# A change to a kernel

A Trainium2 kernel in raw Bass. Each change is traced through the code before it is run; then its result is given, and at the end why.

## The inputs

From the reference program:

~~~python
kernel_name = 'mk_prb_d1_jaxref_r4_bb6ff9'
~~~

The reference program's inputs, by name, type and shape:

~~~text
L0_attn_x: float32 [8, 512, 256]
L0_attn_Wq: float32 [256, 256]
L0_attn_bq: float32 [256]
L0_attn_Wk: float32 [256, 256]
L0_attn_bk: float32 [256]
L0_attn_Wv: float32 [256, 256]
L0_attn_bv: float32 [256]
L0_attn_Wo: float32 [256, 256]
L0_attn_bo: float32 [256]
L0_attn_Aq: float32 [8, 256]
L0_attn_Bq: float32 [256, 8]
L0_attn_Av: float32 [8, 256]
L0_attn_Bv: float32 [256, 8]
L0_ffn_router_w: float32 [256, 8]
L0_ffn_router_b: float32 [8]
L0_ffn_we_gate: float32 [8, 256, 256]
L0_ffn_we_up: float32 [8, 256, 256]
L0_ffn_we_down: float32 [8, 256, 256]
~~~

## The kernel

This version passes the check below. Parts that the changes do not touch are left out, as marked.

~~~python
from contextlib import ExitStack
import concourse.bass as bass
from concourse import mybir
P = 128
ALU = mybir.AluOpType
ACT = mybir.ActivationFunctionType
X = mybir.AxisListType.X
F32 = mybir.dt.float32
F32R = mybir.dt.float32r
I32 = mybir.dt.int32
U32 = mybir.dt.uint32
B, T, C = 8, 512, 256
H, D, R = 16, 16, 8
E = 8
NTOK = B * T
TT = T // P
CC = C // P
G = 4
HG = H // G
UNITS = B * G
NS = HG * TT
STEPS = 2 * TT
EPS = 1e-5
LORA_SCALE = 4.0
ZROW = 96
KROWS = 98
REG_TILES = NTOK // P + 1
REG = REG_TILES * P
SLOT_TILES = 2 * NTOK // P + E
SPARE_TILES = E
ROWS = E * REG + SPARE_TILES * P
C_ID, C_TRI, C_ONE = 0, P, 2 * P
C_IOTA = 3 * P
C_BASE = C_IOTA + TT * E
C_THR = C_BASE + TT * E
C_LOW = C_THR + E * 32
C_P = C_LOW + E * E
C_PAD = C_P + 1
C_END = C_PAD + E
PLAN = {
# ... lines 41 to 45 left out
EPI = ["OT", "NT0", "NT1", "WO0", "WO1", "WO2", "WO3"]
LAST_BATCH = {"NT0", "NT1", "WO0", "WO1", "WO2", "WO3"}
KINDS = {"first": 0, "mid": 1, "last": B - 1}
def uses(kind, g, i):
    out = []
    for name in PLAN.get((g, i), []):
        if kind == "first" and (name in LAST_BATCH or (name == "OT" and g == 0)):
            continue
        if kind == "last" and name == "MT" and g == G - 1:
            continue
        out.append(name)
    return out
def listed(kind):
    return [(g, n) for g in range(G) for i in range(STEPS) for n in uses(kind, g, i)]
N_FIRST, N_MID, N_LAST = len(listed("first")), len(listed("mid")), len(listed("last"))
def misc_before(b, kind, g, name):
    if kind == "start":
        return 0
    if kind == "first":
        return 1 + listed("first").index((g, name))
    if kind == "mid":
        return (b - 1) * N_MID + (1 + N_FIRST + listed("mid").index((g, name)))
    before_last = 1 + N_FIRST + (B - 2) * N_MID
    if kind == "last":
        return before_last + listed("last").index((g, name))
    return before_last + N_LAST + EPI.index(name)
def lora_attention_moe(nc, x, wqT, wkT, wvT, woT, bq, bk, bv, bo, aq, bqT, av, bvT, rw, rb, wg, wu, wd, cst, out):
    qk_scr = nc.dram_tensor("qk_scr", [2, H, 2, D, NTOK], F32).ap()
    v_scr = nc.dram_tensor("v_scr", [NTOK, C], F32).ap()
    xg_scr = nc.dram_tensor("xg_scr", [ROWS, C], F32).ap()
    yg_scr = nc.dram_tensor("yg_scr", [SLOT_TILES * P, C], F32).ap()
    tab_scr = nc.dram_tensor("tab_scr", [P, 2], I32).ap()
    ctx = ExitStack()
    with ctx:
        def sb(name, shape, dt=F32):
            return ctx.enter_context(nc.sbuf_tensor(name, shape, dt))
        def sem(name):
            return ctx.enter_context(nc.semaphore(name))
        def sems(*names):
            return [sem(n) for n in names]
# ... lines 86 to 97 left out
        wd_hi = sb("wd_hi", [P, E, CC, C], F32R)
# ... lines 99 to 115 left out
        both = sb("both", [P, TT, E])
        before = sb("before", [P, TT, E])
# ... lines 118 to 136 left out
        low = sb("low", [P, E, E])
        ends = sb("ends", [P, E])
        past = sb("past", [P, E])
        pastn = sb("pastn", [P, E])
        t_e, t_s, t_o = (sb(n, [P, 1]) for n in ("t_e", "t_s", "t_o"))
        tab_f = sb("tab_f", [P, 2])
        tab_i = sb("tab_i", [P, 2], I32)
        tab_row = sb("tab_row", [1, 2 * P], I32)
        pad_f = sb("pad_f", [P, E])
        pad_i = sb("pad_i", [P, E], I32)
        zero_rows = sb("zero_rows", [P, C])
        stack = sb("stack", [P, G, 2, HG * T], F32R)
        v_st = sb("v_st", [P, TT, C])
        v_aug = sb("v_aug", [P, G, TT, HG, 32])
        with nc.sbuf_tensor("wd_lo", [P, E, CC, C], F32R) as wd_lo:
            pass
        probs = sb("probs", [P, 2, HG * T])
        wgu_lo = stack[:, 2:4, :, :].rearrange("p g a n -> p (g a n)").rearrange("p (e k n) -> p e k n", e=E, k=CC)
        staged = v_aug[:, :, :, :, :].rearrange("p g t h d -> p (g t h d)")
        staged_gu = staged[:, 0:CC * 2 * C].rearrange("p (k n) -> p k n", k=CC)
        staged_d = staged[:, CC * 2 * C:CC * 3 * C].rearrange("p (k n) -> p k n", k=CC)
        nmax = sb("nmax", [P, 2, NS])
        nmax_hi = sb("nmax_hi", [NS, P], F32R)
        nmax_lo = sb("nmax_lo", [NS, P], F32R)
        o_sb = work[:, 0:T]
        on = work[:, T:T + TT * C].rearrange("p (t c) -> p t c", t=TT)
        onT = work[:, T + TT * C:T + TT * C + CC * T].rearrange("p (k n) -> p k n", k=CC)
        res = work[:, 5 * T:5 * T + TT * C].rearrange("p (t c) -> p t c", t=TT)
        yb = work[:, 5 * T + TT * C:5 * T + 3 * TT * C].rearrange("p (k c) -> p k c", k=2 * TT)
        rden = sb("rden", [P, TT, HG, 1])
        pos_g = sb("pos_g", [P, 2 * TT], I32)
        w_g = sb("w_g", [P, 2 * TT])
        def tiles_at(start, n, width):
            return work[:, start:start + n * width].rearrange("p (s c) -> p s c", s=n)
        xg = tiles_at(0, 4, C)
        th, hg, hid = tiles_at(4 * C, 2, C), tiles_at(6 * C, 2, C), tiles_at(8 * C, 2, C)
        yt = tiles_at(10 * C, 2, C)
        xgT = qk_hi[:, :, :].rearrange("p s (l n) -> p s l n", l=2)
        hidT = qk_lo[:, :, :].rearrange("p s (l n) -> p s l n", l=2)
        ident, tri, ones = (consts[:, c:c + P] for c in (C_ID, C_TRI, C_ONE))
        iota_e = consts[:, C_IOTA:C_IOTA + TT * E].rearrange("p (t e) -> p t e", t=TT)
        base_e = consts[:, C_BASE:C_BASE + TT * E].rearrange("p (t e) -> p t e", t=TT)
        s_ps = ctx.enter_context(nc.psum_tensor("s_ps", [P, 4, T], F32))
        st_ps = ctx.enter_context(nc.psum_tensor("st_ps", [P, 2, T], F32))
        o_ps = ctx.enter_context(nc.psum_tensor("o_ps", [P, T], F32))
        misc = ctx.enter_context(nc.psum_tensor("misc", [P, T], F32))
        p_ps, a_xt_ps, v_ps = s_ps[:, 0:2, :], s_ps[:, 2:4, :], st_ps
        rt_ps, rk_ps = o_ps, misc
        prep_ps = [misc, o_ps, p_ps[:, 0, :], p_ps[:, 1, :]]
        gu_ps, dn_ps, xt_ps, ht_ps = s_ps[:, 0:2, :], s_ps[:, 2:4, :], st_ps, [o_ps, misc]
        epi_banks = {"OT": misc, "NT0": s_ps[:, 0, :], "NT1": s_ps[:, 1, :], "WO0": s_ps[:, 2, :], "WO1": s_ps[:, 3, :],
                     "WO2": st_ps[:, 0, :], "WO3": st_ps[:, 1, :]}
        def bank_of(kind, name):
            return epi_banks[name] if kind == "epi" else misc
        w_in, staged_in, whi_done, wlo_done = sems("w_in", "staged_in", "whi_done", "wlo_done")
        settled, bvw, setup = sems("settled", "bvw", "setup")
        prep_full, prep_done = sems("prep_full", "prep_done")
        x_ld = sems("x_ld0", "x_ld1")
        ln_chain, guessed, newton_chain, rstd_done, ln_done = sems("ln_chain", "guessed", "newton_chain", "rstd_done", "ln_done")
        axt_full, xnT_done, qk_full, hi_done, lo_done = sems("axt_full", "xnT_done", "qk_full", "hi_done", "lo_done")
        qk_out = sems("qk_out0", "qk_out1")
        v_full, v_copied, v_out = sems("v_full", "v_copied", "v_out")
        rt_full, logits_done, route_chain, route_ready = sems("rt_full", "logits_done", "route_chain", "route_ready")
        rk_full, row_done, rank_chain, egap_done, pos_ready = sems("rk_full", "row_done", "rank_chain", "egap_done", "pos_ready")
        scattered, ct_full = sems("scattered", "ct_full")
        tab_chain, tab_ready, tab_out, tab_in, rows_ready = sems("tab_chain", "tab_ready", "tab_out", "tab_in", "rows_ready")
        halves_set, zeroed, pad_out, spare_out = sems("halves_set", "zeroed", "pad_out", "spare_out")
        xg_in = [sem(f"xg_in{s}") for s in range(4)]
        y_out = sems("y_out0", "y_out1")
        first_rows_in, rows_in, ones_in, xlo_done, hlo_done = sems("first_rows_in", "rows_in", "ones_in", "xlo_done", "hlo_done")
        xt_full, xgT_done, gu_full, th_done, hg_chain, h_done = sems("xt_full", "xgT_done", "gu_full", "th_done", "hg_chain", "h_done")
        ht_full, hT_done, dn_full, y_done = sems("ht_full", "hT_done", "dn_full", "y_done")
        misc_full, misc_free = sems("misc_full", "misc_free")
        stack_in = [sem(f"stack_in{g}") for g in range(G)]
        max_in = [sem(f"max_in{g}") for g in range(G)]
        s_full, max_done, st_full, exp_done = sems("s_full", "max_done", "st_full", "exp_done")
        av_done, vst_in, vaug_done, osb_ready = sems("av_done", "vst_in", "vaug_done", "osb_ready")
        mt_chain, ot_chain = sems("mt_chain", "ot_chain")
        posg_done, wg_done, yb_in, comb_chain, comb_done = sems("posg_done", "wg_done", "yb_in", "comb_chain", "comb_done")
        res_in, res_out = sems("res_in", "res_out")
        N_W = 15
        LO_SLOTS = (2, 3)
        STACK_DMAS = 5
        SETUPS = 2
        NEWTON = 3
        LN_LINKS, NEWTON_LINKS = TT + 4, 4 * NEWTON
        ROUTE_LINKS, RANK_LINKS = 10, 5
        COMB_LINKS = 3
        TABLE_LINKS = 13
        block = ctx.enter_context(nc.Block())
        def chain(eng, signal, start):
            n = [0]
            def link(ins):
                n[0] += 1
                ins.then_inc(signal, 1)
                eng.wait_ge(signal, start + n[0])
            return link, n
        def settle(eng):
            eng.sem_inc(settled, 1)
        def wait_if(eng, signal, value):
            if not isinstance(value, int) or value > 0:
                eng.wait_ge(signal, value)
        def projections(eng, body):
            body(0, 0, 3)
            with eng.Fori(0, (B - 4) // 2) as i:
                body(2 * i + 1, 1, 3)
                body(2 * i + 2, 0, 3)
            for a in range(B - 3, B):
                body(a, a % 2, min(3, B - 1 - a))
        def zero_pads(eng, experts):
            eng.wait_ge(zeroed, 1)
            eng.wait_ge(tab_ready, 1)
            rows = [eng.value_load(pad_i[0:1, e:e + 1], min_val=e * REG, max_val=e * REG + NTOK) for e in experts]
            for row in rows:
                eng.dma_start(xg_scr[bass.ds(row, P), :], zero_rows[:, :]).then_inc(pad_out, 16)
        def slot_tiles(eng, step):
            for s in (-2, -1, 0, 1):
                step(s, s // 2, s)
            turns = (SLOT_TILES - 4) // 8
            with eng.Fori(0, turns) as i:
                for c in range(2, 10):
                    step(8 * i + c, 4 * i + c // 2, c)
            for s in range(8 * turns + 2, SLOT_TILES + 1):
                step(s, s // 2, s)
        def batches(eng, body):
            body(0, "first")
            with eng.Fori(1, B - 1) as b:
                body(b, "mid")
            body(B - 1, "last")
        def rows_of(dram, a):
            return dram[bass.ds(a * T, T), :].rearrange("(t p) c -> p t c", p=P)
        @block.sync
        def _(sp):
            def load_x(a, s):
                sp.dma_start(x_in[:, s, :, :], rows_of(x, a)).then_inc(x_ld[s], 16)
            def store_qk(a, m):
                sp.wait_ge(lo_done, 4 * a + (m + 1))
                settle(sp)
                for part, src in ((0, qk_hi), (1, qk_lo)):
                    sp.dma_start(qk_scr[m % 2, 8 * (m // 2):8 * (m // 2) + 8, part, :, bass.ds(a * T, T)],
                                 src[:, m % 2, :].bitcast(F32)).then_inc(qk_out[m % 2], 16)
            def load_stack(a, g):
                cols, hs = bass.ds(a * T, T), slice(HG * g, HG * g + HG)
                q_pair = qk_scr[0, hs, :, :, cols].rearrange("h l d n -> (l d) h n")
                k_pair = qk_scr[1, hs, :, :, cols].rearrange("h l d n -> (l d) h n")
                k_hi, k_lo = (qk_scr[1, hs, p, :, cols].rearrange("h d n -> d h n") for p in (0, 1))
                for row, j, src in ((0, 0, q_pair), (32, 0, q_pair), (0, 1, k_pair), (32, 1, k_lo), (48, 1, k_hi)):
                    dst = stack[row:row + src.shape[0], g, j, :].bitcast(F32).rearrange("p (h n) -> p h n", h=HG)
                    sp.dma_start(dst, src).then_inc(stack_in[g], 16)
            def load_max(b, g, freed):
                sp.wait_ge(misc_free, freed)
                for row, src in ((ZROW, nmax_hi), (ZROW + 1, nmax_lo)):
                    sp.dma_start(stack[row:row + 1, g, 0, :].bitcast(F32).rearrange("p (r q) -> p r q", r=NS),
                                 src[:, :].bitcast(F32)).then_inc(max_in[g], 16)
# ... lines 291 to 304 left out
            def expert_weights(e):
                wait_if(sp, wlo_done, e)
                settle(sp)
                for src, dst in ((wg, staged_gu[:, :, 0:C]), (wu, staged_gu[:, :, C:2 * C]), (wd, staged_d)):
                    sp.dma_start(dst, src[bass.ds(e, 1), :, :].rearrange("e (k p) n -> p (e k) n", p=P)).then_inc(staged_in, 16)
            def fixed_rows(g, signal):
                for rows, j in ((slice(64, ZROW), slice(0, 2)), (slice(ZROW, KROWS), slice(1, 2))):
                    sp.dma_start(stack[rows, g, j, :].bitcast(F32), stack[rows, 0, j, :].bitcast(F32)).then_inc(signal, 16)
            def load_table():
                sp.wait_ge(tab_ready, 1)
                sp.dma_start(tab_scr, tab_i[:, :]).then_inc(tab_out, 16)
                zero_pads(sp, range(E // 2))
                sp.wait_ge(tab_out, 16)
                sp.dma_start(tab_row[:, :], tab_scr.rearrange("(o p) c -> o (p c)", o=1)).then_inc(tab_in, 16)
# ... lines 319 to 343 left out
            def load_v(b):
                wait_if(sp, vaug_done, G * b)
                if not isinstance(b, int):
                    settle(sp)
                sp.dma_start(v_st[:, :, :], rows_of(v_scr, b)).then_inc(vst_in, 16)
            def load_xg(s, c):
                n = sp.value_load(tab_row[0:1, bass.ds(2 * s, 1)], min_val=0, max_val=ROWS // P - 1)
                wait_if(sp, xt_full, s - 3)
                sp.dma_start(xg[:, c % 4, :], xg_t[bass.ds(n, 1), :, :].rearrange("o p c -> (o p) c")).then_inc(xg_in[c % 4], 16)
            def expert_step(s, half, c):
                if c == -2:
                    for k in range(3):
                        load_xg(k, k)
                if c + 5 < SLOT_TILES:
                    load_xg(s + 5, c + 5)
                if c == -2:
                    sp.wait_ge(v_out, 16 * B)
                    for q in range(2):
                        sp.wait_ge(qk_out[q], 64 * B)
                    load_max(0, 0, 1)
                    fixed_rows(1, first_rows_in)
                    load_stack(0, 1)
                    load_v(0)
                if c >= 1:
                    sp.wait_ge(y_done, s)
                    sp.dma_start(yg_scr[bass.ds(P * s - P, P), :], yt[:, (c - 1) % 2, :]).then_inc(y_out[(c - 1) % 2], 16)
            slot_tiles(sp, expert_step)
            def load_res(d):
                wait_if(sp, res_out, 16 * d)
                if not isinstance(d, int):
                    settle(sp)
                sp.dma_start(res, rows_of(x, d)).then_inc(res_in, 16)
            def store_out(d, freed):
                sp.wait_ge(misc_free, freed)
                if not isinstance(d, int):
                    settle(sp)
                sp.dma_start(rows_of(out, d), res).then_inc(res_out, 16)
            sp.wait_ge(gu_full, SLOT_TILES)
            for g in LO_SLOTS:
                fixed_rows(g, rows_in)
                load_stack(0, g)
            sp.wait_ge(dn_full, SLOT_TILES)
            for s in range(2):
                sp.wait_ge(y_out[s], 16 * (SLOT_TILES // 2))
            def attention(b, kind):
                if kind != "first":
                    sp.wait_ge(st_full, NS * G * b)
                    settle(sp)
                    load_stack(b, 3)
                else:
                    load_res(0)
                def max_of_next(g):
                    load_max(b if g < 3 else b + 1, (g + 1) % G, misc_before(b, kind, g, "MT") + 1)
                def next_stack(g):
                    sp.wait_ge(st_full, NS * G * b + NS * (g + 1))
                    settle(sp)
                    load_stack(b + 1, g)
                max_of_next(0)
                if kind != "last":
                    load_v(b + 1)
                    next_stack(0)
                max_of_next(1)
                if kind != "last":
                    next_stack(1)
                if kind != "first":
                    store_out(b - 1, misc_before(b, kind, 1, "WO3") + 1)
                max_of_next(2)
                if kind != "last":
                    next_stack(2)
                    if kind != "first":
                        load_res(b)
                    max_of_next(3)
                elif kind != "first":
                    load_res(b)
            batches(sp, attention)
            for t in range(TT):
                sp.wait_ge(misc_free, misc_before(0, "epi", 0, f"WO{t}") + 1)
                sp.dma_start(out[(B - 1) * T + P * t:(B - 1) * T + P * t + P, :], res[:, t, :]).then_inc(res_out, 16)
            sp.wait_ge(res_out, 16 * (B - 1 + TT))
        @block.tensor
        def _(pe):
            pe.wait_ge(w_in, 16 * N_W)
            for k, (lo_a, lo_b) in enumerate(((aq_s, bqT_s), (av_s, bvT_s))):
                for c in range(CC):
                    last = pe.matmul(prep_ps[k][:, C * c:C * c + C], lo_a[:, P * c:P * c + P], lo_b[:, :], start=True, stop=True)
                last.then_inc(prep_full, 1)
            pe.matmul(prep_ps[2][:, 0:E], ones[0:1, :], rb_row[:, :], start=True, stop=True).then_inc(prep_full, 1)
            pe.wait_ge(bvw, 1)
            for k in range(CC):
                pe.matmul(prep_ps[3][:, 0:C], bv_wide[:, k, :], wo_s[:, k, :], start=(k == 0), stop=False)
            pe.matmul(prep_ps[3][:, 0:C], ones[0:1, :], bo_row[:, :], start=False, stop=True).then_inc(prep_full, 1)
            def transpose_x(a, s):
                pe.wait_ge(ln_done, TT * a + TT)
                for k in range(CC):
                    wait_if(pe, xnT_done, 2 * a - 1 + k)
                    for t in range(TT):
                        last = pe.transpose(a_xt_ps[:, k, P * t:P * t + P], xn[:, s, t, P * k:P * k + P], ident)
                    last.then_inc(axt_full, 1)
            def ranks(a):
                pe.wait_ge(route_ready, a + 1)
                wait_if(pe, row_done, a)
                pe.matmul(rk_ps[:, 0:TT * E], tri, both[:, :, :].rearrange("p t e -> p (t e)"), start=True, stop=False)
                pe.matmul(rk_ps[:, 0:TT * E], ones, before[:, :, :].rearrange("p t e -> p (t e)"), start=False, stop=True)\
                    .then_inc(rk_full, 1)
            def project(a, s, more):
# ... lines 449 to 463 left out
                for m in range(4):
# ... lines 465 to 469 left out
                    if m == 1:
                        ranks(a)
                        if more == 0:
                            pe.wait_ge(logits_done, B)
                            pe.matmul(rt_ps[:, 0:E], ones, seen[:, :], start=True, stop=True).then_inc(ct_full, 1)
                    if m == 2 and more:
                        transpose_x(a + 1, 1 - s)
            transpose_x(0, 0)
            pe.wait_ge(prep_done, 4)
            projections(pe, project)
            def use(b, kind, g, name):
                bank = bank_of(kind, name)
                after = {"NT1": "NT0", "WO1": "WO0", "WO2": "WO0", "WO3": "WO0"}.get(name, name) if kind == "epi" else name
                wait_if(pe, misc_free, misc_before(b, kind, g, after))
                if name == "MT":
                    u1, par = (0, 0) if kind == "start" else (G * b + g + 1, (g + 1) % 2)
                    pe.wait_ge(max_done, NS * (u1 + 1))
                    last = pe.transpose(bank[0:NS, 0:P], nmax[:, par, :], ident)
                elif name == "OT":
                    w = UNITS - 1 if kind == "epi" else G * b + g - 1
                    pe.wait_ge(osb_ready, w + 1)
                    for t in range(TT):
                        last = pe.transpose(bank[:, P * t:P * t + P], o_sb[:, P * t:P * t + P], ident)
                elif name in ("NT0", "NT1"):
                    k = int(name[2])
                    for t in range(TT):
                        last = pe.transpose(bank[:, P * t:P * t + P], on[:, t, P * k:P * k + P], ident)
                else:
                    t = int(name[2])
                    for k in range(CC):
                        last = pe.matmul(bank[:, 0:C], onT[:, k, P * t:P * t + P], wo_s[:, k, :], start=(k == 0), stop=(k == CC - 1))
                last.then_inc(misc_full, 1)
            def score(v, g, k):
                j, t = k // TT, k % TT
                wait_if(pe, max_done, NS * v + (k - 3))
                pe.matmul(s_ps[:, k % 4, :], stack[0:ZROW, g, 0, T * j + P * t:T * j + P * t + P],
                          stack[0:ZROW, g, 1, T * j:T * j + T], start=True, stop=True).then_inc(s_full, 1)
            pe.wait_ge(row_done, B)
            pe.wait_ge(lo_done, 4 * B)
            pe.wait_ge(v_copied, 2 * B)
            pe.wait_ge(xnT_done, 2 * B)
            pe.wait_ge(stack_in[0], 16 * STACK_DMAS)
            for k in range(NS):
                score(0, 0, k)
            use(0, "start", 0, "MT")
            pe.wait_ge(wlo_done, E)
            pe.wait_ge(tab_in, 16)
            pe.wait_ge(tab_ready, 1)
            pe.wait_ge(max_done, NS)
            pe.wait_ge(misc_free, 1)
            expert_reg = [pe.alloc_register(f"expert_{k}") for k in range(4)]
            def expert_of(c):
                return pe.snap(expert_reg[c % 4], min_val=0, max_val=E - 1)
            def transpose_tile(s, half, c):
                pe.wait_ge(xg_in[c % 4], tile_loads(s, c))
                wait_if(pe, xlo_done, s - 1)
                for k in range(CC):
                    last = pe.transpose(xt_ps[:, c % 2, P * k:P * k + P], xg[:, c % 4, P * k:P * k + P], ident)
                last.then_inc(xt_full, 1)
            def tile_loads(s, c):
                return 16 * (s // 4 + 1) if isinstance(s, int) else 4 * s + (16 - 4 * (c % 4))
            def load_expert(s, c):
                pe.reg_load(expert_reg[c % 4], tab_row[0:1, bass.ds(2 * s + 1, 1)])
            def product(dst, xT, w_hi, w_lo, e, between=None):
                for k in range(CC):
                    if k == CC - 1 and between:
                        between()
                    for l, w in ((0, w_hi), (0, w_lo), (1, w_hi)):
                        last = pe.matmul(dst, xT[:, l, P * k:P * k + P], w[:, bass.ds(e, 1), k, :].rearrange("p o n -> p (o n)"),
                                         start=(k == 0 and w is w_hi and l == 0), stop=(k == CC - 1 and l == 1))
                return last
            def gate_up(s, c):
                e = expert_of(c)
                pe.wait_ge(xlo_done, s + 1)
                wait_if(pe, h_done, s - 1)
                next_expert = (lambda: load_expert(s + 1, c + 1)) if c + 1 < SLOT_TILES else None
                product(gu_ps[:, c % 2, :], xgT[:, c % 2, :, :], wgu_hi, wgu_lo, e, next_expert).then_inc(gu_full, 1)
            def transpose_hidden(s, c):
                pe.wait_ge(h_done, s + 1)
                wait_if(pe, hlo_done, s - 1)
                for k in range(CC):
                    last = pe.transpose(ht_ps[c % 2][:, P * k:P * k + P], hid[:, c % 2, P * k:P * k + P], ident)
                last.then_inc(ht_full, 1)
            def down(s, c):
                e = expert_of(c)
                pe.wait_ge(hlo_done, s + 1)
                wait_if(pe, y_done, s - 1)
                product(dn_ps[:, c % 2, 0:C], hidT[:, c % 2, :, :], wd_hi, wd_lo, e).then_inc(dn_full, 1)
            def expert_step(s, half, c):
                if 0 <= c + 1 < SLOT_TILES:
                    gate_up(s + 1, c + 1)
                if 0 <= c < SLOT_TILES:
                    transpose_hidden(s, c)
                if c + 3 < SLOT_TILES:
                    transpose_tile(s + 3, half, c + 3)
                if c >= 1:
                    down(s - 1, c - 1)
            load_expert(0, 0)
            transpose_tile(0, 0, 0)
            slot_tiles(pe, expert_step)
            def score_t(u, g, n):
                t, j = n // HG, n % HG
                wait_if(pe, exp_done, NS * u + (n - 1))
                pe.matmul(st_ps[:, n % 2, :], stack[0:KROWS, g, 1, T * j + P * t:T * j + P * t + P],
                          stack[0:KROWS, g, 0, T * j:T * j + T], start=True, stop=True).then_inc(st_full, 1)
            def attend(w, g, t, half):
                if t == 0 and half == 0:
                    pe.wait_ge(vaug_done, w + 1)
                    wait_if(pe, osb_ready, w)
                pe.wait_ge(exp_done, NS * w + HG * (t + 1))
                n = T // 2 * half
                for j in range(HG):
                    last = pe.matmul(o_ps[32 * j:32 * j + 32, n:n + T // 2], v_aug[:, g, t, j, :],
                                     probs[:, t % 2, T * j + n:T * j + n + T // 2],
                                     start=(t == 0 and half == 0), stop=(t == TT - 1 and half == 1), tile_position=(0, 32 * j))
                if half == 1:
                    last.then_inc(av_done, 1)
            pe.wait_ge(y_done, SLOT_TILES)
            pe.wait_ge(hlo_done, SLOT_TILES)
            pe.wait_ge(h_done, SLOT_TILES)
            pe.wait_ge(stack_in[1], 16 * STACK_DMAS)
            pe.wait_ge(first_rows_in, 16 * 2)
            for k in range(NS):
                score(1, 1, k)
            pe.wait_ge(rows_in, 16 * 2 * len(LO_SLOTS))
            def attention(b, kind):
                for g in range(G):
                    u = G * b + g
                    ahead = kind != "last" or g < 2
                    for i in range(STEPS):
                        if i == 0:
                            pe.wait_ge(max_in[g], 32 * b + 32)
                            if ahead:
                                a = b if g < 2 else b + 1
                                pe.wait_ge(stack_in[(g + 2) % G], 16 * STACK_DMAS * a + 16 * STACK_DMAS)
                        for q in range(2):
                            score_t(u, g, 2 * i + q)
                            if ahead:
                                score(u + 2, (g + 2) % G, 2 * i + q)
                            if q == 0:
                                for name in uses(kind, g, i):
                                    use(b, kind, g, name)
                            elif i >= 2:
                                attend(u, g, i // 2 - 1, i % 2)
                            elif kind != "first" or g > 0:
                                attend(u - 1, (g - 1) % G, TT - 1, i)
# ... lines 616 to 621 left out
        def _(act):
            def copy_xnT(a, s):
                wait_if(act, rt_full, a - 1)
                for k in range(CC):
                    act.wait_ge(axt_full, 2 * a + (k + 1))
                    act.copy(xnT[:, s, k, :], a_xt_ps[:, k, :]).then_inc(xnT_done, 1)
            def weight_exp(a):
                act.wait_ge(route_ready, a + 1)
                act.activation(egap[:, :], gap[:, :], ACT.Exp).then_inc(egap_done, 1)
            def project(a, s, more):
# ... lines 632 to 646 left out
                for src, dst in ((staged_gu, wgu_hi), (staged_d, wd_hi)):
                    act.copy(dst[:, bass.ds(a, 1), :, :].rearrange("p e k n -> p (e k) n"), src).then_inc(whi_done, 1)
                if more == 0:
                    zero_pads(act, range(E // 2, E))
# ... lines 651 to 653 left out
            def tokens_high(s, c):
                act.wait_ge(xt_full, s + 1)
                wait_if(act, gu_full, s - 1)
                act.copy(xgT[:, c % 2, 0, :], xt_ps[:, c % 2, 0:C]).then_inc(xgT_done, 1)
            def expert_step(s, half, c):
                p = c % 2
                if 0 <= c + 1 < SLOT_TILES:
                    act.wait_ge(gu_full, s + 2)
                    wait_if(act, h_done, s)
                    act.activation(th[:, 1 - p, :], gu_ps[:, 1 - p, 0:C], ACT.Tanh, scale=0.5).then_inc(th_done, 1)
                if 0 <= c < SLOT_TILES:
                    act.wait_ge(ht_full, s + 1)
                    wait_if(act, dn_full, s - 1)
                    act.copy(hidT[:, p, 0, :], ht_ps[p][:, 0:C]).then_inc(hT_done, 1)
                if c + 3 < SLOT_TILES:
                    tokens_high(s + 3, c + 3)
# ... lines 670 to 672 left out
            slot_tiles(act, expert_step)
            def use(b, kind, g, name):
                if name in ("NT0", "NT1"):
                    act.wait_ge(misc_full, misc_before(b, kind, g, name) + 1)
                    act.copy(onT[:, int(name[2]), :], bank_of(kind, name)[:, :]).then_inc(misc_free, 1)
            def out_copy(w):
                act.wait_ge(av_done, TT * (w + 1))
                wait_if(act, ot_chain, w)
                act.copy(o_sb, o_ps[:, :]).then_inc(osb_ready, 1)
            act.wait_ge(dn_full, SLOT_TILES)
            for s in range(2):
                act.wait_ge(y_out[s], 16 * (SLOT_TILES // 2))
            def attention(b, kind):
                for g in range(G):
                    u = G * b + g
                    for i in range(STEPS):
                        for q in range(2):
                            n = 2 * i + q
                            t, j = n // HG, n % HG
                            if n == 4 and (kind != "first" or g > 0):
                                out_copy(u - 1)
                            act.wait_ge(st_full, NS * u + (n + 1))
                            if j == 0:
                                wait_if(act, av_done, TT * u + (t - 1))
                            act.activation(probs[:, t % 2, T * j:T * j + T], st_ps[:, n % 2, :],
                                           ACT.Exp, scale=float(D) ** -0.5).then_inc(exp_done, 1)
                        for name in uses(kind, g, i):
                            use(b, kind, g, name)
# ... lines 701 to 705 left out
        def _(dve):
# ... lines 707 to 724 left out
            def normalise(a, s):
                dve.wait_ge(rstd_done, a + 1)
                wait_if(dve, scattered, 16 * 2 * TT * (a - 1))
                for t in range(TT):
                    dve.tensor_scalar(xn[:, s, t, :], x_in[:, s, t, :], moments[:, s, t, 0:1], rstd[:, s, t:t + 1],
                                      ALU.subtract, ALU.mult).then_inc(ln_done, 1)
            def low_part(a, m):
                dve.wait_ge(hi_done, 4 * a + (m + 1))
                dve.scalar_tensor_tensor(qk_lo[:, m % 2, :], p_ps[:, m % 2, :], bias_qk[:, m % 2, m // 2:m // 2 + 1],
                                         qk_hi[:, m % 2, :].bitcast(F32), ALU.add, ALU.subtract).then_inc(lo_done, 1)
# ... lines 735 to 822 left out
            def output_rows():
                link, n = chain(dve, tab_chain, TABLE_LINKS)
                link(dve.tensor_tensor(shift[:, :], ends[:, :], tiles_of[:, :], ALU.subtract))
                link(dve.tensor_scalar(shift[:, :], shift[:, :], float(P), None, ALU.mult))
                link(dve.tensor_tensor(shift[:, :], shift[:, :], consts[:, C_BASE:C_BASE + E], ALU.subtract))
                link(dve.tensor_tensor(is_e[:, :, :], e_all[:, :, :].rearrange("p t c -> p (t c)").unsqueeze(2).to_broadcast([P, B * TT * 2, E]),
                                       consts[:, C_IOTA:C_IOTA + E].unsqueeze(1).to_broadcast([P, B * TT * 2, E]), ALU.is_equal))
                link(dve.tensor_tensor(is_e[:, :, :], is_e[:, :, :], shift[:, :].unsqueeze(1).to_broadcast([P, B * TT * 2, E]), ALU.mult))
                link(dve.tensor_reduce(moved[:, :], is_e[:, :, :], X, ALU.add))
                link(dve.tensor_tensor(moved[:, :], moved[:, :], pos_all[:, :, :].rearrange("p t c -> p (t c)"), ALU.add))
                dve.tensor_copy(y_row[:, :], moved[:, :]).then_inc(rows_ready, 1)
# ... lines 834 to 851 left out
            projections(dve, project)
            def use(b, kind, g, name):
                n, bank = misc_before(b, kind, g, name) + 1, bank_of(kind, name)
                if name == "MT":
                    dve.wait_ge(misc_full, n)
                    v = 0 if kind == "start" else G * b + g + 1
                    if kind != "start":
                        dve.wait_ge(max_in[g], 32 * b + 32)
                    dve.tensor_copy(nmax_hi[:, :], bank[0:NS, 0:P]).then_inc(mt_chain, 1)
                    dve.wait_ge(mt_chain, v + 1)
                    dve.tensor_tensor(nmax_lo[:, :], bank[0:NS, 0:P], nmax_hi[:, :].bitcast(F32), ALU.subtract).then_inc(misc_free, 1)
                elif name == "OT":
                    w, gw = (UNITS - 1, G - 1) if kind == "epi" else (G * b + g - 1, (g - 1) % G)
                    o4 = bank[:, :].rearrange("p (t h n) -> p t h n", t=TT, h=HG)
                    dve.wait_ge(misc_full, n)
                    dve.reciprocal(rden[:, :, :, :], o4[:, :, :, D:D + 1]).then_inc(ot_chain, 1)
                    dve.wait_ge(ot_chain, w + 1)
                    dst = on[:, :, D * HG * gw:D * HG * gw + D * HG].rearrange("p t (h d) -> p t h d", h=HG)
                    dve.tensor_tensor(dst, o4[:, :, :, 0:D], rden[:, :, :, :].to_broadcast([P, TT, HG, D]), ALU.mult)\
                       .then_inc(misc_free, 1)
                elif name[0:2] == "WO":
                    t = int(name[2])
                    d = B - 1 if kind == "epi" else b - 1
                    dve.wait_ge(misc_full, n)
                    if t == 0:
                        dve.wait_ge(comb_done, d + 1)
                    dve.tensor_tensor(res[:, t, :], bank[:, 0:C], res[:, t, :], ALU.add).then_inc(misc_free, 1)
            def maxima(v, g, k):
                dve.wait_ge(s_full, NS * v + (k + 1))
                dve.tensor_reduce(nmax[:, g % 2, k:k + 1], s_ps[:, k % 4, :], X, ALU.max, negate=True).then_inc(max_done, 1)
            for k in range(NS):
                maxima(0, 0, k)
            use(0, "start", 0, "MT")
            def tokens_low(s, c):
                dve.wait_ge(xgT_done, s + 1)
                q = c % 2
                dve.tensor_tensor(xgT[:, q, 1, :], xt_ps[:, q, 0:C], xgT[:, q, 0, :].bitcast(F32), ALU.subtract).then_inc(xlo_done, 1)
            def expert_step(s, half, c):
                p = c % 2
                if 0 <= c + 1 < SLOT_TILES:
                    dve.wait_ge(th_done, s + 2)
                    dve.scalar_tensor_tensor(hg[:, 1 - p, :], th[:, 1 - p, :], 1.0, gu_ps[:, 1 - p, 0:C], ALU.add, ALU.mult)\
                       .then_inc(hg_chain, 1)
                    dve.wait_ge(hg_chain, s + 2)
                    wait_if(dve, ht_full, s)
                    dve.tensor_tensor(hid[:, 1 - p, :], gu_ps[:, 1 - p, C:2 * C], hg[:, 1 - p, :], ALU.mult).then_inc(h_done, 1)
                if 0 <= c < SLOT_TILES:
                    dve.wait_ge(hT_done, s + 1)
                    dve.tensor_tensor(hidT[:, p, 1, :], ht_ps[p][:, 0:C], hidT[:, p, 0, :].bitcast(F32), ALU.subtract).then_inc(hlo_done, 1)
                if c + 3 < SLOT_TILES:
                    tokens_low(s + 3, c + 3)
                if c >= 1:
                    dve.wait_ge(dn_full, s)
                    q = (c - 1) % 2
                    wait_if(dve, y_out[q], 16 * ((s - 1) // 2) if isinstance(s, int) else 8 * s - (8 if q == 0 else 16))
                    dve.tensor_copy(yt[:, q, :], dn_ps[:, q, 0:C]).then_inc(y_done, 1)
            tokens_low(0, 0)
            slot_tiles(dve, expert_step)
            for k in range(NS):
                maxima(1, 1, k)
            output_rows()
            for s in range(2):
                dve.wait_ge(y_out[s], 16 * (SLOT_TILES // 2))
            def attention(b, kind):
                for g in range(G):
                    for i in range(STEPS):
                        if kind != "last" or g < 2:
                            maxima(G * b + g + 2, g, 2 * i)
                            maxima(G * b + g + 2, g, 2 * i + 1)
                        for name in uses(kind, g, i):
                            use(b, kind, g, name)
            batches(dve, attention)
            for name in EPI:
                use(0, "epi", 0, name)
        @block.gpsimd
        def _(pool):
            def refine(a, s):
                pool.wait_ge(guessed, a + 1)
                link, n = chain(pool, newton_chain, NEWTON_LINKS * a)
                for k in range(NEWTON):
                    link(pool.tensor_tensor(newton[:, :], rstd[:, s, :], rstd[:, s, :], ALU.mult))
                    link(pool.tensor_tensor(newton[:, :], newton[:, :], half_var[:, s, :], ALU.mult))
                    link(pool.tensor_tensor(newton[:, :], three_halves[:, :], newton[:, :], ALU.subtract))
                    link(pool.tensor_tensor(rstd[:, s, :], rstd[:, s, :], newton[:, :], ALU.mult))
                pool.sem_inc(rstd_done, 1)
                assert n[0] == NEWTON_LINKS, n
            def scatter(a, s):
                pool.wait_ge(pos_ready, a + 1)
                settle(pool)
                for t in range(TT):
                    for c in range(2):
                        pool.indirect_dma_start(xg_scr, bass.IndirectOffsetOnAxis(pos_b[:, t, c:c + 1], 0), xn[:, s, t, :], None)\
                            .then_inc(scattered, 16)
            def project(a, s, more):
                if more >= 2:
                    refine(a + 2, s)
                scatter(a, s)
            pool.wait_ge(halves_set, 1)
            refine(0, 0)
            pool.memset(stack[64:ZROW, 0, :, :].rearrange("p a n -> p (a n)").bitcast(F32), 0.0).then_inc(setup, 1)
            pool.memset(stack[ZROW:KROWS, 0, 1, :].bitcast(F32), 1.0).then_inc(setup, 1)
            pool.wait_ge(setup, SETUPS)
            refine(1, 1)
            projections(pool, project)
            def place_v(b, g):
                pool.wait_ge(vst_in, 16 * b + 16)
                wait_if(pool, av_done, TT * G * b + (TT * g - 12) if not isinstance(b, int) or b > 0 else 0)
                settle(pool)
                src = v_st[:, :, D * HG * g:D * HG * g + D * HG].rearrange("p t (h d) -> p t h d", h=HG)
                pool.tensor_copy(v_aug[:, g, :, :, 0:D], src).then_inc(vaug_done, 1)
            def gather(b):
                settle(pool)
                pool.tensor_copy(pos_g[:, :], y_row[:, bass.ds(2 * TT * b, 2 * TT)]).then_inc(posg_done, 1)
                pool.tensor_copy(w_g[:, :], w_all[:, bass.ds(TT * b, TT), :].rearrange("p t c -> p (t c)")).then_inc(wg_done, 1)
                pool.wait_ge(posg_done, b + 1)
                settle(pool)
                for k in range(2 * TT):
                    pool.indirect_dma_start(yb[:, k, :], None, yg_scr, bass.IndirectOffsetOnAxis(pos_g[:, k:k + 1], 0))\
                        .then_inc(yb_in, 16)
            def combine(b):
# ... lines 972 to 976 left out
                pool.wait_ge(comb_chain, start + 1)
                settle(pool)
                pool.tensor_tensor(yb, yb, w_g[:, :].unsqueeze(2).to_broadcast([P, 2 * TT, C]), ALU.mult).then_inc(comb_chain, 1)
                y2 = yb.rearrange("p (t c) n -> p t c n", c=2)
                pool.wait_ge(comb_chain, start + 2)
                settle(pool)
                pool.tensor_tensor(res, res, y2[:, :, 0, :], ALU.add).then_inc(comb_chain, 1)
                pool.wait_ge(comb_chain, start + 3)
                settle(pool)
                last = pool.tensor_tensor(res, res, y2[:, :, 1, :], ALU.add)
                last.then_inc(comb_done, 1)
                pool.wait_ge(comb_done, b + 1)
            pool.wait_ge(wlo_done, E)
            pool.memset(v_aug[:, :, :, :, :].rearrange("p g t h d -> p (g t h) d")[:, :, D:32], 1.0).then_inc(ones_in, 1)
            pool.wait_ge(ones_in, 1)
            for g in range(G - 1):
                place_v(0, g)
            pool.wait_ge(rows_ready, 1)
            for s in range(2):
                pool.wait_ge(y_out[s], 16 * (SLOT_TILES // 2))
            def attention(b, kind):
                place_v(b, G - 1)
                gather(b)
                if kind != "last":
                    place_v(b + 1, 0)
                    place_v(b + 1, 1)
                combine(b)
                if kind != "last":
                    place_v(b + 1, 2)
            batches(pool, attention)
def _constants():
    import numpy as np
    c = np.zeros((P, C_END), np.float32)
    c[:, C_ID:C_ID + P] = np.eye(P)
    c[:, C_TRI:C_TRI + P] = np.triu(np.ones((P, P)), 1)
    c[:, C_ONE:C_ONE + P] = 1.0
    c[:, C_IOTA:C_IOTA + TT * E] = np.tile(np.arange(E), TT)
    c[:, C_BASE:C_BASE + TT * E] = np.tile(np.arange(E) * REG, TT)
    c[:, C_THR:C_THR + E * 32] = np.tile(np.arange(32) * P, E)
# ... lines 1016 to 1019 left out
def kernel(**inputs):
# ... lines 1021 to 1033 left out
    for name, v in given.items():
        arrays[f"in_{name}"] = np.ascontiguousarray(v)
        args.append(nc.dram_tensor(f"in_{name}", v.shape, mybir.dt.from_np(v.dtype), kind="ExternalInput").ap())
    args.append(nc.dram_tensor("out_0", (NTOK, C), F32, kind="ExternalOutput").ap())
# ... lines 1038 to 1041 left out
~~~

## The check

Each version is built for the chip and then run in the instruction-level simulator with its race detector on. The run must end, and the outputs must be finite and agree with the reference within bounds. A version can fail by a data race, a semaphore race, a deadlock, NaN or inf, wrong values, a read of memory that it has not written, or a refusal by the build. The simulator fills memory that was never written with NaN and refuses most reads of bytes that still belong to an earlier tile.

## Change 1, to the kernel above

~~~diff
--- before.py
+++ after.py
@@ -146,6 +146,7 @@
         pad_i = sb("pad_i", [P, E], I32)
         zero_rows = sb("zero_rows", [P, C])
         stack = sb("stack", [P, G, 2, HG * T], F32R)
+        q_now = sb("q_now", [ZROW, T], F32R)
         v_st = sb("v_st", [P, TT, C])
         v_aug = sb("v_aug", [P, G, TT, HG, 32])
         with nc.sbuf_tensor("wd_lo", [P, E, CC, C], F32R) as wd_lo:
@@ -183,10 +184,14 @@
         p_ps, a_xt_ps, v_ps = s_ps[:, 0:2, :], s_ps[:, 2:4, :], st_ps
         rt_ps, rk_ps = o_ps, misc
         prep_ps = [misc, o_ps, p_ps[:, 0, :], p_ps[:, 1, :]]
-        gu_ps, dn_ps, xt_ps, ht_ps = s_ps[:, 0:2, :], s_ps[:, 2:4, :], st_ps, [o_ps, misc]
+        gu_ps, xt_ps, ht_ps = s_ps[:, 0:2, :], st_ps, [o_ps, misc]
+        dn_ps = s_ps[:, 2, 0:C]
+        early_ps = s_ps[:, 3, :]
         epi_banks = {"OT": misc, "NT0": s_ps[:, 0, :], "NT1": s_ps[:, 1, :], "WO0": s_ps[:, 2, :], "WO1": s_ps[:, 3, :],
                      "WO2": st_ps[:, 0, :], "WO3": st_ps[:, 1, :]}
         def bank_of(kind, name):
+            if kind == "start":
+                return early_ps
             return epi_banks[name] if kind == "epi" else misc
         w_in, staged_in, whi_done, wlo_done = sems("w_in", "staged_in", "whi_done", "wlo_done")
         settled, bvw, setup = sems("settled", "bvw", "setup")
@@ -209,6 +214,7 @@
         misc_full, misc_free = sems("misc_full", "misc_free")
         stack_in = [sem(f"stack_in{g}") for g in range(G)]
         max_in = [sem(f"max_in{g}") for g in range(G)]
+        q_now_in = sem("q_now_in")
         s_full, max_done, st_full, exp_done = sems("s_full", "max_done", "st_full", "exp_done")
         av_done, vst_in, vaug_done, osb_ready = sems("av_done", "vst_in", "vaug_done", "osb_ready")
         mt_chain, ot_chain = sems("mt_chain", "ot_chain")
@@ -249,14 +255,18 @@
             rows = [eng.value_load(pad_i[0:1, e:e + 1], min_val=e * REG, max_val=e * REG + NTOK) for e in experts]
             for row in rows:
                 eng.dma_start(xg_scr[bass.ds(row, P), :], zero_rows[:, :]).then_inc(pad_out, 16)
-        def slot_tiles(eng, step):
+        def slot_tiles(eng, step, early=None, between=None):
             for s in (-2, -1, 0, 1):
                 step(s, s // 2, s)
-            turns = (SLOT_TILES - 4) // 8
-            with eng.Fori(0, turns) as i:
-                for c in range(2, 10):
-                    step(8 * i + c, 4 * i + c // 2, c)
-            for s in range(8 * turns + 2, SLOT_TILES + 1):
+            for v in range(2):
+                with eng.Fori(0, HG) as j:
+                    for q in range(2 * TT):
+                        step(8 * HG * v + 8 * j + (q + 2), 4 * HG * v + 4 * j + (q + 2) // 2, q + 2)
+                        if early:
+                            early(v, j, q)
+                if between:
+                    between(v)
+            for s in range(2 * 8 * HG + 2, SLOT_TILES + 1):
                 step(s, s // 2, s)
         def batches(eng, body):
             body(0, "first")
@@ -360,14 +370,13 @@
                     sp.wait_ge(v_out, 16 * B)
                     for q in range(2):
                         sp.wait_ge(qk_out[q], 64 * B)
-                    load_max(0, 0, 1)
                     fixed_rows(1, first_rows_in)
                     load_stack(0, 1)
                     load_v(0)
                 if c >= 1:
                     sp.wait_ge(y_done, s)
                     sp.dma_start(yg_scr[bass.ds(P * s - P, P), :], yt[:, (c - 1) % 2, :]).then_inc(y_out[(c - 1) % 2], 16)
-            slot_tiles(sp, expert_step)
+            slot_tiles(sp, expert_step, between=lambda v: load_max(0, 0, 1) if v == 0 else None)
             def load_res(d):
                 wait_if(sp, res_out, 16 * d)
                 if not isinstance(d, int):
@@ -508,15 +517,9 @@
             pe.wait_ge(lo_done, 4 * B)
             pe.wait_ge(v_copied, 2 * B)
             pe.wait_ge(xnT_done, 2 * B)
-            pe.wait_ge(stack_in[0], 16 * STACK_DMAS)
-            for k in range(NS):
-                score(0, 0, k)
-            use(0, "start", 0, "MT")
             pe.wait_ge(wlo_done, E)
             pe.wait_ge(tab_in, 16)
             pe.wait_ge(tab_ready, 1)
-            pe.wait_ge(max_done, NS)
-            pe.wait_ge(misc_free, 1)
             expert_reg = [pe.alloc_register(f"expert_{k}") for k in range(4)]
             def expert_of(c):
                 return pe.snap(expert_reg[c % 4], min_val=0, max_val=E - 1)
@@ -553,8 +556,8 @@
             def down(s, c):
                 e = expert_of(c)
                 pe.wait_ge(hlo_done, s + 1)
-                wait_if(pe, y_done, s - 1)
-                product(dn_ps[:, c % 2, 0:C], hidT[:, c % 2, :, :], wd_hi, wd_lo, e).then_inc(dn_full, 1)
+                wait_if(pe, y_done, s)
+                product(dn_ps, hidT[:, c % 2, :, :], wd_hi, wd_lo, e).then_inc(dn_full, 1)
             def expert_step(s, half, c):
                 if 0 <= c + 1 < SLOT_TILES:
                     gate_up(s + 1, c + 1)
@@ -566,7 +569,24 @@
                     down(s - 1, c - 1)
             load_expert(0, 0)
             transpose_tile(0, 0, 0)
-            slot_tiles(pe, expert_step)
+            def early(v, j, q):
+                t = q // 2
+                if q == 0:
+                    pe.wait_ge(q_now_in, j + (HG * v + 1))
+                if q % 2 == 0:
+                    pe.matmul(early_ps, q_now[:, P * t:P * t + P], stack[0:ZROW, v, 1, bass.ds(T * j, T)],
+                              start=True, stop=True).then_inc(s_full, 1)
+                else:
+                    pe.wait_ge(max_done, TT * j + (NS * v + t + 1))
+                    settle(pe)
+            def between(v):
+                if v == 0:
+                    use(0, "start", 0, "MT")
+                    pe.wait_ge(misc_free, 1)
+                    pe.wait_ge(stack_in[1], 16 * STACK_DMAS)
+                    pe.wait_ge(first_rows_in, 16 * 2)
+            pe.wait_ge(stack_in[0], 16 * STACK_DMAS)
+            slot_tiles(pe, expert_step, early, between)
             def score_t(u, g, n):
                 t, j = n // HG, n % HG
                 wait_if(pe, exp_done, NS * u + (n - 1))
@@ -587,10 +607,6 @@
             pe.wait_ge(y_done, SLOT_TILES)
             pe.wait_ge(hlo_done, SLOT_TILES)
             pe.wait_ge(h_done, SLOT_TILES)
-            pe.wait_ge(stack_in[1], 16 * STACK_DMAS)
-            pe.wait_ge(first_rows_in, 16 * 2)
-            for k in range(NS):
-                score(1, 1, k)
             pe.wait_ge(rows_in, 16 * 2 * len(LO_SLOTS))
             def attention(b, kind):
                 for g in range(G):
@@ -879,9 +895,6 @@
             def maxima(v, g, k):
                 dve.wait_ge(s_full, NS * v + (k + 1))
                 dve.tensor_reduce(nmax[:, g % 2, k:k + 1], s_ps[:, k % 4, :], X, ALU.max, negate=True).then_inc(max_done, 1)
-            for k in range(NS):
-                maxima(0, 0, k)
-            use(0, "start", 0, "MT")
             def tokens_low(s, c):
                 dve.wait_ge(xgT_done, s + 1)
                 q = c % 2
@@ -904,11 +917,17 @@
                     dve.wait_ge(dn_full, s)
                     q = (c - 1) % 2
                     wait_if(dve, y_out[q], 16 * ((s - 1) // 2) if isinstance(s, int) else 8 * s - (8 if q == 0 else 16))
-                    dve.tensor_copy(yt[:, q, :], dn_ps[:, q, 0:C]).then_inc(y_done, 1)
+                    dve.tensor_copy(yt[:, q, :], dn_ps).then_inc(y_done, 1)
             tokens_low(0, 0)
-            slot_tiles(dve, expert_step)
-            for k in range(NS):
-                maxima(1, 1, k)
+            def early(v, j, q):
+                if q % 2 == 0:
+                    k = TT * j + q // 2
+                    dve.wait_ge(s_full, TT * j + (NS * v + q // 2 + 1))
+                    dve.tensor_reduce(nmax[:, v, bass.ds(k, 1)], early_ps, X, ALU.max, negate=True).then_inc(max_done, 1)
+            def between(v):
+                if v == 0:
+                    use(0, "start", 0, "MT")
+            slot_tiles(dve, expert_step, early, between)
             output_rows()
             for s in range(2):
                 dve.wait_ge(y_out[s], 16 * (SLOT_TILES // 2))
@@ -989,6 +1008,14 @@
             pool.wait_ge(wlo_done, E)
             pool.memset(v_aug[:, :, :, :, :].rearrange("p g t h d -> p (g t h) d")[:, :, D:32], 1.0).then_inc(ones_in, 1)
             pool.wait_ge(ones_in, 1)
+            for v in range(2):
+                pool.wait_ge(stack_in[v], 16 * STACK_DMAS)
+                if v == 1:
+                    pool.wait_ge(first_rows_in, 16 * 2)
+                with pool.Fori(0, HG) as j:
+                    pool.tensor_copy(q_now[:, :], stack[0:ZROW, v, 0, bass.ds(T * j, T)].bitcast(F32)).then_inc(q_now_in, 1)
+                    pool.wait_ge(s_full, TT * j + (NS * v + TT))
+                    settle(pool)
             for g in range(G - 1):
                 place_v(0, g)
             pool.wait_ge(rows_ready, 1)
~~~

### Trace

1. Hunks in order.
- `q_now` [96, 512] F32R in SBUF is added.
- `dn_ps` shrinks to `s_ps[:, 2, 0:C]`. `early_ps` is bank 3 of `s_ps`. `bank_of("start")` now returns `early_ps`, not `misc`.
- Semaphore `q_now_in` is added.
- `slot_tiles` becomes two loops of HG=4 trips, 8 steps each, with hooks `early` and `between`.
- SP: `load_max(0,0,1)` moves from step -2 to after the first loop.
- PE: the scores of groups 0 and 1 and the start `MT` leave their old places; `down` waits `y_done` s instead of s-1; `early` and `between` are added.
- DVE: `maxima(0..)` and `maxima(1..)` become `early`; the `yt` copy reads the single `dn_ps`.
- Pool: copies into `q_now` and waits `s_full`, before `place_v`.

2. Loop cover. SLOT_TILES = 8192/128 + 8 = 72. The first four steps are -2..1. For v=0, s = 8j+q+2 gives 2..33; for v=1, 32+8j+q+2 gives 34..65; the tail starts at 2*32+2 = 66 and ends at 72. Before, 8 trips covered 2..65, so the set is the same. The static c is q+2, and s-c is a multiple of 8, so `c % 4` and `c % 2` stay right. `tile_loads` at s=37, c=5 gives 148+12 = 160 = 16*(37//4+1). The farthest load in the loops is 65+5 = 70, and the tail's first is 71.

3. `down` on one bank. At step s, PE calls `down(s-1)` and waits `y_done` >= s-1, meaning tiles up to s-2 are copied. DVE copies tile s-2 at its step s-1, after `dn_full` >= s-1, which PE's step s-1 supplies. At step 1, `down(0)` waits nothing; at step 2 it needs `y_done` 1. Can DVE be stuck behind `early` before that copy? The copy ends the step and `early` follows it, so no cycle arises here. Write after read on bank 2 is therefore ordered.

4. `early` on bank 3. At even q, PE issues one matmul after its step; DVE waits `TT*j + (NS*v + q//2 + 1)` and reduces. At odd q, PE waits `max_done` at the same value. Trip v=0, j=0: `s_full` 1, 2, 3, 4 with `max_done` 1..4. Middle trip v=1, j=2: 25..28. Last trip: 29..32. The next matmul always follows the reduce of the last one. Between the matmul and the PE wait lies one step; its needs from DVE are in step q-1 and step q, and any reduce that DVE passes before them has its matmul already queued. No loop of waits.

5. PSUM conflicts and flags. gu uses banks 0 and 1, dn bank 2, early bank 3; xt, o and misc are elsewhere. The Trainium skill's PSUM page says `first_mm` clears the bits of one 2 KiB bank, so an `early` matmul with start does not disturb an open `product` group in bank 0, 1 or 2. DVE reading bank 3 beside PE writing bank 2 touches different banks.

6. `q_now`. Pool copies `stack[0:ZROW, v, 0, ds(T*j,T)]`, raising `q_now_in` to 1..4 and then 5..8. PE at q=0 waits j+HG*v+1. Pool then waits `s_full` >= TT*j+NS*v+TT: 4, 8, 12, 16, 20, up to 32, so all four readers of the old j are done before the overwrite. PE cannot go past j without the new copy. Semaphore increments sit on the matmuls themselves, which the PSUM page calls a true completion signal. GpSimd reads and writes SBUF only; the output is F32R and 96 partitions start at 0. The rows carry the stack's own F32R parts, so a copy loses nothing.

7. Who writes those stack bytes? Rows 0..63 come by `load_stack`: Pool waits `stack_in[v]` >= 80. Rows 64..95 of group 0 are Pool's memset, closed by `pool.wait_ge(setup, SETUPS)`. For group 1 they come by `fixed_rows(1)`, and Pool waits `first_rows_in` 32. PE reads `stack[0:ZROW, v, 1]`: it waits `stack_in[0]` before the loops, gets the memset order through `q_now_in`, and waits `stack_in[1]` and `first_rows_in` in `between(0)`. Does `wgu_lo` overlap? It is `stack[:, 2:4]`; the groups read are 0 and 1.

8. The start `MT`. After v=0, PE has waited `max_done` 16, so bank 3 is free and `nmax[:, 0, :]` is full. It transposes into `early_ps[0:16, 0:128]`, giving `misc_full` 1. DVE writes `nmax_hi` and `nmax_lo`, giving `misc_free` 1, and PE waits that before v=1 writes bank 3. SP waits `misc_free` 1 after step 33 and writes rows 96 and 97 of group 0, j=0; the early readers touch rows 0..95 only.

9. Could SP's stop there starve the others? By then SP has issued `load_xg` to tile 38; PE's step 33 needs tile 36. DVE's step 33 waits `y_out[0]` 8*33-8 = 256, sixteen stores, tiles 0..30, all issued. ACT needs nothing newer. So `MT` is reached and SP goes on.

10. Removed PE waits. `max_done` NS and `misc_free` 1 guarded banks 0..3 and `misc` against the old scores and `MT`, which no longer precede the tiles. Projection readers are still covered by `row_done`, `lo_done`, `v_copied`, `xnT_done` and `tab_ready`. The `stack_in[0]` wait now follows `transpose_tile(0, 0, 0)`. Could ACT overwrite `qk_hi` as `xgT` before the stores have read it? `load_stack(0,0)` concerned batch 0 columns only, so the old wait by itself did not show that the last batch's stores were done; the guard would have to be in ACT's lines 670 to 672, which are left out.

11. Into attention. `score(2, 2, k)` waits `max_done` 29..32 for k=0..3; PE has already seen 32, and `h_done` and `y_done` 72 free banks 0..2. The first attention `MT` uses `misc`, last held by `ht_ps[1]`, with `hlo_done` 72 waited. DVE's `maxima(2,0)` rewrites `nmax[:, 0]` after DVE itself waited `misc_full` 1. Pool's last wait, `s_full` 32, may see a higher count, but all increments come from PE, whose matmuls complete in program order.

12. Pool delay. `place_v(0, g)` now follows the tile loops. Its consumer is `attend`, behind `vaug_done`; no tile step waits on it, so no deadlock. `stack_in` cannot be raised by a later batch before Pool's waits, since PE needs `q_now_in` first.

13. Space grows by 2 KiB per partition; the total cannot be formed because allocations are left out. `wd_lo` and `probs` are each 16 KiB and still coincide, as `q_now` comes before both.

14. Weighing. No fault was found. The riskiest new access is Pool's overwrite of `q_now` while PE uses it, closed by `pool.wait_ge(s_full, TT * j + (NS * v + TT))`. Remaining doubt rests on the unseen space total and ACT's unseen wait. The forecast is a pass.

Verdict before the run: it passes the check (chance of passing: 82 in 100).

### Result

The version passed the check.

## Why change 1 passed

A near version failed with a data race:

~~~text
PsumBankConflict: PSUM bank conflict (core 0): PE WRITE(s_ps) and the earlier DVE READ(s_ps) both use PSUM bank 2, partitions 0-31, and nothing orders them: the earlier instruction is DVE instruction #455 and engine PE is only synchronized with DVE instructions through #453.
Prior Instruction I-7501 : DVE TensorCopy wait:S[dn_full]>=1 out=[dt.float32@work_set+2560:[[7168, 128], [1, 256]]] in=[dt.float32@s_ps_set+1024:[[2048, 128], [1, 256]]]  update:S[y_done]++1
[cut]
~~~

From that version to this one:

~~~diff
--- before.py
+++ after.py
@@ -186,5 +186,5 @@
         prep_ps = [misc, o_ps, p_ps[:, 0, :], p_ps[:, 1, :]]
         gu_ps, xt_ps, ht_ps = s_ps[:, 0:2, :], st_ps, [o_ps, misc]
-        dn_ps = s_ps[:, 2, :].rearrange("p (s n) -> p s n", s=2)
+        dn_ps = s_ps[:, 2, 0:C]
         early_ps = s_ps[:, 3, :]
         epi_banks = {"OT": misc, "NT0": s_ps[:, 0, :], "NT1": s_ps[:, 1, :], "WO0": s_ps[:, 2, :], "WO1": s_ps[:, 3, :],
@@ -557,6 +557,6 @@
                 e = expert_of(c)
                 pe.wait_ge(hlo_done, s + 1)
-                wait_if(pe, y_done, s - 1)
-                product(dn_ps[:, c % 2, 0:C], hidT[:, c % 2, :, :], wd_hi, wd_lo, e).then_inc(dn_full, 1)
+                wait_if(pe, y_done, s)
+                product(dn_ps, hidT[:, c % 2, :, :], wd_hi, wd_lo, e).then_inc(dn_full, 1)
             def expert_step(s, half, c):
                 if 0 <= c + 1 < SLOT_TILES:
@@ -918,5 +918,5 @@
                     q = (c - 1) % 2
                     wait_if(dve, y_out[q], 16 * ((s - 1) // 2) if isinstance(s, int) else 8 * s - (8 if q == 0 else 16))
-                    dve.tensor_copy(yt[:, q, :], dn_ps[:, q, 0:C]).then_inc(y_done, 1)
+                    dve.tensor_copy(yt[:, q, :], dn_ps).then_inc(y_done, 1)
             tokens_low(0, 0)
             def early(v, j, q):
~~~

The tightest place is the down projection, which now has one PSUM bank. The kernel before the change gave `dn_ps` the slice `s_ps[:, 2:4, :]`, so consecutive tiles fell in banks 2 and 3 and `wait_if(pe, y_done, s - 1)` sufficed: the tile two back had been copied out. With bank 3 given to `early_ps`, every tile uses bank 2, and `wait_if(pe, y_done, s)` makes PE wait until the previous tile's copy is done.

The near version split bank 2 into two column halves but kept `s - 1`. There `down(1)` waits for no copy and may write columns 256 to 511 while DVE reads tile 0. The message's prior instruction is that read: I-7501 waits `dn_full` >= 1 and reads `s_ps` from offset 1024, bank 2, 256 columns. PE was synchronized only through DVE instruction #453, and the copy is #455. The PE instruction is not in the printed part; it is likely a matmul of `down(1)`.

The rule is the Trainium skill's PSUM page: two engines on one bank and quadrant collide even at disjoint columns. The message names both, bank 2 and partitions 0-31. By that page the near version risks `PSUM_COLLISION` on a chip; not run.

The other new sharing closes too: PE waits `max_done`, and after the start `MT` also `misc_free`, before rewriting bank 3, and Pool waits `s_full` before refilling `q_now`.

The trace in hindsight. Step 3 decided it: at step 2 `down(1)` needs `y_done` 1, which is what the near version lacked.

Step 9 is false in "sixteen stores, tiles 0..30": the sixteen stores on `y_out[0]` are the even tiles of that range. Its conclusion holds.

Step 12 is false in "now follows the tile loops": Pool's last wait, `s_full` 32, is met by the matmul after step 64, so `place_v(0, 0)` may start while steps 65 to 72 remain. Its finding of no deadlock stands.

Step 10's ACT guard and step 13's space total rested on left-out lines. The pass settles that the build found room and that the checker met no race there.

To carry over. When a double-buffered PSUM tile is cut to one bank, move the writer's wait from the copy two tiles back to the copy one tile back. Splitting the bank into column halves does not replace the second bank, because the hazard counts by bank and quadrant.
